# A change to a kernel

A Trainium2 kernel in raw Bass. Each change is traced through the code before it is run; then its result is given, and at the end why.

## The inputs

From the reference program:

~~~python
kernel_name = 'mk_adaln_d2_jaxref_r8_2b1cf7'
~~~

The reference program's inputs, by name, type and shape:

~~~text
L0_attn_query: float32 [4, 1024, 128]
L0_attn_Wq: float32 [128, 128]
L0_attn_bq: float32 [128]
L0_attn_Wk: float32 [128, 128]
L0_attn_bk: float32 [128]
L0_attn_Wv: float32 [128, 128]
L0_attn_bv: float32 [128]
L0_attn_Wo: float32 [128, 128]
L0_attn_bo: float32 [128]
L0_ffn_Wr: float32 [128, 8]
L0_ffn_br: float32 [8]
L0_ffn_W1: float32 [8, 128, 512]
L0_ffn_b1: float32 [8, 512]
L0_ffn_W2: float32 [8, 512, 128]
L0_ffn_b2: float32 [8, 128]
L0_c: float32 [4, 128]
L0_wmod: float32 [128, 768]
L1_attn_Wd_q_w: float32 [128, 64]
L1_attn_Wd_q_b: float32 [64]
L1_attn_Wu_q_w: float32 [64, 128]
L1_attn_Wu_q_b: float32 [128]
L1_attn_Wq_r_w: float32 [64, 128]
L1_attn_Wq_r_b: float32 [128]
L1_attn_Wk_r_w: float32 [128, 128]
L1_attn_Wk_r_b: float32 [128]
L1_attn_Wd_kv_w: float32 [128, 64]
L1_attn_Wd_kv_b: float32 [64]
L1_attn_Wu_k_w: float32 [64, 128]
L1_attn_Wu_k_b: float32 [128]
L1_attn_Wu_v_w: float32 [64, 128]
L1_attn_Wu_v_b: float32 [128]
L1_attn_Wo_w: float32 [128, 128]
L1_attn_Wo_b: float32 [128]
L1_ffn_router_w: float32 [16, 128]
L1_ffn_gate_up_proj: float32 [16, 128, 256]
L1_ffn_down_proj: float32 [16, 128, 128]
L1_ffn_shared_gate_w: float32 [512, 128]
L1_ffn_shared_up_w: float32 [512, 128]
L1_ffn_shared_down_w: float32 [128, 512]
L1_c: float32 [4, 128]
L1_wmod: float32 [128, 768]
~~~

## The kernel

This version passes the check below. Parts that the changes do not touch are left out, as marked.

~~~python
from contextlib import ExitStack
import concourse.bass as bass
import numpy as np
from concourse import mybir
F32, BF16, I32 = mybir.dt.float32, mybir.dt.bfloat16, mybir.dt.int32
ALU = mybir.AluOpType
ACT = mybir.ActivationFunctionType
AX = mybir.AxisListType
P = 128
B, L = 4, 1024
TB = L // P
NT = B * TB
H, HD = 16, 8
# ... lines 14 to 21 left out
SA, CA, GA, SB, CB, GB = range(6)
# ... lines 23 to 30 left out
    def __init__(self, eng, sem, base=0):
        self.eng, self.sem, self.base, self.n = eng, sem, base, 0
# ... lines 33 to 38 left out
class Names:
    turn, halves, lasting = 0, (), ()
# ... lines 41 to 43 left out
        cls.turn, cls.halves, cls.lasting = 0, (free[LASTING:LASTING + HALF], free[LASTING + HALF:]), free[:LASTING]
# ... lines 45 to 57 left out
    def sb(self, name, shape, dt=F32):
        return self.ctx.enter_context(self.nc.sbuf_tensor(self.prefix + name, shape, dt))
    def ps(self, name, shape, dt=F32):
        return self.ctx.enter_context(self.nc.psum_tensor(self.prefix + name, shape, dt))
    def sem(self, name):
        self.sems.append(self.nc.alloc_semaphore(self.prefix + name, next(self.numbers)))
        return self.sems[-1]
def wait_apart(eng, sem, value, least=1):
# ... lines 66 to 77 left out
def bounded_gate_on(eng, link, M, tmp, l, g):
    gv, s, a = M.mod[:, l, :, g * P:(g + 1) * P], tmp[:, 0:B, :], tmp[:, B:2 * B, :]
    link(eng.tensor_scalar(s, gv, 0.0, 2.0, ALU.is_ge, ALU.mult))
    link(eng.tensor_scalar(s, s, -1.0, None, ALU.add))
    link(eng.tensor_tensor(a, s, gv, ALU.mult))
    link(eng.tensor_scalar(a, a, 0.25, None, ALU.max))
    link(eng.tensor_tensor(gv, s, a, ALU.mult))
def variance_and_mean(dve, link, M, tiles, var_ready, sign=1.0):
    st, d, v, mean = M.stats[:, tiles, :], M.ln_d[:, tiles], M.ln_v[:, tiles], M.mean[:, tiles]
    link(dve.tensor_tensor(d, st[:, :, 1], st[:, :, 4], ALU.subtract))
    link(dve.scalar_tensor_tensor(out=v, in0=d, scalar=P / 4.0, in1=d, op0=ALU.mult, op1=ALU.mult))
# ... lines 89 to 93 left out
def turn_order():
# ... lines 95 to 105 stand in the diff
            order += [("xT", b + 2, 0), ("xT", b + 2, 1)]
    return {use: u for u, use in enumerate(order)}
def phase_front(nc, D, M):
    at = turn_order()
    with Names(nc, "fr_") as n:
        ld_c, ld_x, ld_qkv, ld_o, ld_later = n.sem("ld_c"), [n.sem(f"ld_x{b}") for b in range(B)], n.sem("ld_qkv"), n.sem("ld_o"), n.sem("ld_later")
        sig_exp, dve_step, pool_step, sc_ready = n.sem("sig_exp"), n.sem("dve_step"), n.sem("pool_step"), n.sem("sc_ready")
        col_mm, modcol_ready, mod_mm, mod_out, mod_ready = n.sem("col_mm"), n.sem("modcol_ready"), n.sem("mod_mm"), n.sem("mod_out"), n.sem("mod_ready")
        stats_ready, rstd_ready, norm1, norm2_dve, norm2_act = (n.sem("stats_ready"), n.sem("rstd_ready"), n.sem("norm1"),
# ... lines 115 to 124 left out
        psC = [n.ps(f"psC{i}", [P, 512]) for i in range(3)]
        wmod0, cT = n.sb("wmod0", [P, 6 * P]), n.sb("cT", [P, 2, B])
        e, sc, scb0 = n.sb("sig_e", [P, 2, B]), n.sb("silu_c", [P, 2, B]), n.sb("silu_c_bc", [P, B, P])
        tmp = n.sb("tmp", [P, 2 * B, P])
        var_d, nmr = n.sb("var_d", [P, TB]), n.sb("nmr", [P, NT])
        hT, hT2 = n.sb("hT", [P, L]), n.sb("hT2", [P, L])
# ... lines 131 to 138 left out
        ctx, ctxT = n.sb("ctx", [P, TB, P]), n.sb("ctxT", [P, L])
# ... lines 140 to 146 left out
        later = [
            (M.wmod1, D["wmod"][:, 1, :]), (M.wr0, D["wr0"]), (M.br0, D["br0"].partition_broadcast(P)),
            (M.tri, D["tri"]), (M.lane, D["lane"].partition_broadcast(P)), (M.idents, D["idents"].partition_broadcast(P)),
            (M.tiles, D["tiles"].partition_broadcast(P)), (M.pcol, D["pcol"]), (M.ip1, D["ip1"].partition_broadcast(P)),
# ... lines 151 to 162 left out
        with nc.Block() as block:
            @block.sync
            def _(sp):
# ... lines 166 to 185 left out
                sp.wait_ge(ld_later, 16 * (len(later) - EARLY_LOADS))
            @block.gpsimd
            def _(pool):
                link = Link(pool, pool_step)
                def first_rstd(b):
                    pool.wait_ge(var_ready, 1 if b == 0 else 2)
                    pool.tensor_tensor(M.rstd[:, tiles_of(b)], M.ln_v[:, tiles_of(b)], M.half[:, 0:TB], ALU.pow).then_inc(rstd_ready, 1)
                def second_rstd(b):
                    v, mean, r = M.ln_v[:, tiles_of(b)], M.mean[:, tiles_of(b)], M.rstd[:, tiles_of(b)]
                    if b < B - 1:
                        pool.wait_ge(stats_ready, b + 1)
                        st = M.stats[:, tiles_of(b), :]
                        link(pool.tensor_tensor(var_d[:], st[:, :, 1], st[:, :, 4], ALU.subtract))
                        pool.tensor_tensor(mean, st[:, :, 1], st[:, :, 4], ALU.add)
                        link(pool.tensor_tensor(v, var_d[:], var_d[:], ALU.mult))
                        link(pool.tensor_scalar(v, v, P / 4.0, None, ALU.mult))
                        pool.tensor_scalar(mean, mean, 0.5, None, ALU.mult)
                        link(pool.tensor_tensor(v, v, st[:, :, 2], ALU.add))
                        link(pool.tensor_tensor(v, v, st[:, :, 5], ALU.add))
                        link(pool.tensor_scalar(v, v, 1.0 / P, LN_EPS, ALU.mult, ALU.add))
                    else:
                        pool.wait_ge(var_ready, 3)
# ... lines 208 to 218 stand in the diff
                link(pool.tensor_tensor(bog[:], M.bo0[:].unsqueeze(1).to_broadcast([P, B, P]), ga, ALU.mult))
                def add_bias(b):
                    pool.wait_ge(norm1, 2 * b + 2)
                    xb = M.x[:, tiles_of(b), :]
                    pool.tensor_tensor(xb, xb, bog[:, b, :].unsqueeze(1).to_broadcast([P, TB, P]), ALU.add).then_inc(bog_added, 1)
                for b in range(B):
                    add_bias(b)
                cb = M.mod[:, 0, :, CB * P:(CB + 1) * P]
                pool.tensor_scalar(cb, cb, 1.0, None, ALU.add).then_inc(mod_ready, 1)
                for b in range(B):
                    second_rstd(b)
            @block.vector
            def _(dve):
                link = Link(dve, dve_step)
                def stats(tiles):
                    for i in tiles:
# ... lines 235 to 249 left out
                def normalise1(b):
                    dve.wait_ge(rstd_ready, b + 1)
                    for t in range(TB):
                        i = b * TB + t
                        ins = dve.tensor_scalar(M.h[:, i, :], M.x[:, i, :], M.mean[:, i:i + 1], M.rstd[:, i:i + 1], ALU.subtract, ALU.mult)
                        if t % 4 == 3:
                            ins.then_inc(norm1, 1)
                def normalise2(b):
                    dve.wait_ge(rstd_ready, B + b + 1)
# ... lines 259 to 269 left out
                def context(b, g):
                    t0, t1 = groups[g]
# ... lines 272 to 297 left out
                def modulate(b):
                    hb = M.h[:, tiles_of(b), :]
                    dve.wait_ge(mod_ready, 1)
                    dve.wait_ge(t_mm, at["hT", b, 1] + 1)
# ... lines 302 to 304 left out
                def add_output(b, j):
# ... lines 306 to 308 left out
                    dve.tensor_tensor(xj, xj, psC[j][:].rearrange("p (t f) -> p t f", t=4), ALU.add).then_inc(x_added, 1)
# ... lines 310 to 324 left out
                dve.tensor_copy(scb0[:], sc[:, 0, :].unsqueeze(2).to_broadcast([P, B, P])).then_inc(sc_ready, 1)
# ... lines 326 to 334 left out
                variance(slice(TB, NT), first_stats(3))
# ... lines 336 to 342 stand in the diff
                        if b == 0:
                            dve.wait_ge(ld_o, 16 * (len(outer) + EARLY_LOADS))
                        summary(b)
                    if ahead:
                        bias_kv(b + 1, 0)
                        bias_kv(b + 1, 1)
                    if now:
                        for g in range(NG):
                            context(b, g)
                    if ahead:
                        bias_kv(b + 1, 2)
                        bias_kv(b + 1, 3)
# ... lines 355 to 367 stand in the diff
                        add_output(b, 1)
# ... lines 369 to 376 left out
            def _(act):
# ... lines 378 to 395 left out
                def turn_context(b, j):
                    ps = turned("ctxT", b, j)
                    if b >= 1:
                        act.wait_ge(o_mm, 2 * (b - 1) + j + 1)
                    act.activation(ctxT[:, cols[j]], ps[:], ACT.Copy).then_inc(t_out, 1)
                def keep_logits(b):
                    ps = turned("logits", b, 0)
                    act.activation(M.lg0[:, tiles_of(b), :].rearrange("p t e -> p (t e)"), ps[:, 0:TB * E0], ACT.Copy).then_inc(t_out, 1)
# ... lines 404 to 418 left out
                def normalise2(b):
                    act.wait_ge(rstd_ready, B + b + 1)
# ... lines 421 to 426 left out
                def modulation(u):
                    b, (c0, c1) = mod_parts(u)
                    act.wait_ge(mod_mm, u + 1)
                    act.activation(M.mod[:, 0, b, c0:c1], psC[u % 3][:, 0:c1 - c0], ACT.Copy).then_inc(mod_out, 1)
# ... lines 431 to 437 left out
                for b in range(-1, B + 1):
                    now, ahead = 0 <= b < B, b + 1 < B
# ... lines 440 to 456 stand in the diff
                        turn_hT(b + 2, 0)
                        turn_hT(b + 2, 1)
            @block.tensor
            def _(pe):
# ... lines 461 to 465 left out
                def turn(kind, b, j):
                    ps = bank(kind, b, j)
                    for t in range(4):
                        i = 4 * j + t
                        if kind == "ctxT":
                            if t == 0:
                                pe.wait_ge(ctx_ready, NG * b + (2 if j == 0 else 3))
                            src = ctx[:, i, :]
                        else:
                            if t == 0 and kind == "xT":
                                pe.wait_ge(norm1, 2 * b + j + 1)
                            elif t == 0:
                                pe.wait_ge(norm2_act if j else norm2_dve, b + 1)
                            src = M.h[:, b * TB + i, :]
                        mm = pe.transpose(ps[:, t * P:(t + 1) * P], src, M.ident[:])
                    mm.then_inc(t_mm, 1)
                def logits(b):
                    ps = bank("logits", b, 0)
                    pe.wait_ge(t_out, at["hT", b, 1] + 1)
# ... lines 485 to 487 left out
                def queries(b, j):
                    k = 2 * b + j
                    pe.wait_ge(t_out, at["xT", b, j] + 1)
                    if k >= 1:
                        pe.wait_ge(q_act, k)
                    pe.matmul(psQ[:], M.wq0[:], hT[:, cols[j]], start=True, stop=True).then_inc(q_mm, 1)
# ... lines 494 to 514 left out
                def numerators(b, g):
# ... lines 516 to 523 left out
                    t0, t1 = groups[g]
# ... lines 525 to 527 left out
                def output(b, j):
                    if b == 0 and j == 0:
                        pe.wait_ge(wog_ready, 1)
                    pe.wait_ge(t_out, at["ctxT", b, j] + 1)
# ... lines 532 to 542 left out
                for u in range(2 * B):
                    b, (c0, c1) = mod_parts(u)
                    if u >= 3:
                        pe.wait_ge(mod_out, u - 2)
                    pe.matmul(psC[u % 3][:, 0:c1 - c0], scb0[:, b, :], wmod0[:, c0:c1], start=True, stop=True).then_inc(mod_mm, 1)
# ... lines 548 to 552 left out
                for b in range(-1, B + 1):
                    now, ahead = 0 <= b < B, b + 1 < B
# ... lines 555 to 559 left out
                    if now:
                        for g in range(NG):
                            numerators(b, g)
                    if ahead:
# ... lines 564 to 579 stand in the diff
                        logits(b - 1)
                    if b + 2 < B:
                        turn("xT", b + 2, 0)
                        turn("xT", b + 2, 1)
class Dispatch:
    def __init__(self, n, M, E, NS, psR, psN, psI, ohlo):
        self.M, self.E, self.NS, self.psR, self.psN, self.psI, self.ohlo = M, E, NS, psR, psN, psI, ohlo
# ... lines 587 to 591 left out
        self.t1, self.oh = n.sb("t1", [P, NT, E]), n.sb("oh", [P, NT, E], BF16)
# ... lines 593 to 609 left out
        link(dve.scalar_tensor_tensor(out=self.t1[:], in0=hit[:], scalar=-64.0,
                                      in1=self.per_expert(self.M.idents[:, 0:self.E]), op0=ALU.mult, op1=ALU.add))
        link(dve.tensor_reduce(self.first[:], self.t1[:], AX.X, ALU.min))
    def choose(self, dve, link):
        dve.tensor_tensor(self.oh[:], self.t1[:], self.per_tile(self.first[:]), ALU.is_equal).then_inc(self.oh_ready, 1)
# ... lines 615 to 633 left out
        link(dve.scalar_tensor_tensor(out=self.t1[:], in0=self.per_expert(self.starts[:]), scalar=float(P),
                                      in1=self.psR[:, 0:NT * self.E].rearrange("p (t e) -> p t e", e=self.E),
                                      op0=ALU.mult, op1=ALU.add))
# ... lines 637 to 640 left out
    def tiles(self, dve, link):
        M, NS = self.M, self.NS
        link(dve.tensor_scalar(self.hii[:], M.slot[:], P.bit_length() - 1, None, ALU.arith_shift_right))
        link(dve.tensor_copy(self.hif[:], self.hii[:]))
        link(dve.scalar_tensor_tensor(out=self.lof[:], in0=self.hif[:], scalar=-float(P), in1=self.posf[:],
                                      op0=ALU.mult, op1=ALU.add))
# ... lines 647 to 658 left out
    def owners(self, dve, link):
        NS = self.NS
# ... lines 661 to 665 left out
    def sources(self, dve, link):
        NS = self.NS
        dve.wait_ge(self.inv_mm, 1)
        link(dve.tensor_scalar(self.tile_row[:], self.psI[:, NS:2 * NS], float(P), -float(P), ALU.mult, ALU.add))
        link(dve.scalar_tensor_tensor(out=self.tile_row[:], in0=self.tile_row[:], scalar=0.0, in1=self.psI[:, 0:NS],
                                      op0=ALU.max, op1=ALU.add))
# ... lines 672 to 690 left out
GT = 4
LAG_T, LAG_Y = 3, 4
RING = 4
WINDOW = 3
def phase_ffn0(nc, D, M):
    E, NS = E0, NS0
    with Names(nc, "f0_") as n:
# ... lines 698 to 700 left out
        mod_mm, mod_out = n.sem("mod_mm"), n.sem("mod_out")
        got = [n.sem(f"got{i}") for i in range(NS // GT)]
# ... lines 703 to 715 left out
        tmp = n.sb("tmp", [P, 2 * B, P])
# ... lines 717 to 721 left out
        with nc.Block() as block:
# ... lines 723 to 731 left out
            def _(pool):
# ... lines 733 to 759 stand in the diff
            def _(act):
                def modulated(b):
                    act.wait_ge(mod_mm, b + 1)
                    act.activation(M.mod[:, 1, b, :], mod_ps[b % 2][:, 0:6 * P], ACT.Copy).then_inc(mod_out, 1)
                act.wait_ge(shifted, 1)
                act.activation(disp.t1[:], disp.t1[:], ACT.Exp).then_inc(exp_done, 1)
                for b in range(B):
                    modulated(b)
                for k in range(NS + LAG_T):
                    q = k // GT
                    if k < NS and k % GT == 0:
# ... lines 771 to 773 left out
                        act.activation(xT[q % 2][:].rearrange("p t e -> p (t e)"), psX[q % 2][:], ACT.Copy).then_inc(xT_ready, 1)
# ... lines 775 to 781 left out
            def _(dve):
# ... lines 783 to 785 left out
                dve.tensor_tensor(disp.t1[:], lg[:], disp.per_tile(disp.first[:]), ALU.subtract).then_inc(shifted, 1)
# ... lines 787 to 891 left out
NGRP = B * H // QUAD
KC = L // P
# ... lines 894 to 899 left out
VC = QUAD * (HD + 1)
STORES = (3, 4)
# ... lines 902 to 906 left out
def load_group(sp, M, g, a):
# ... lines 908 to 911 left out
    sp.dma_start(M.V[a][:, :, 0:VC], M.v_rows[g]).then_inc(M.group_in[a], 16)
def declare_heads(M, n):
    M.Q = [n.sb(f"Q{i}", [P, 2, L], BF16) for i in range(NBUF)]
    M.K = [n.sb(f"K{i}", [P, 2, L], BF16) for i in range(NBUF)]
    M.V = [n.sb(f"V{i}", [P, KC, VC + VW], F32) for i in range(NBUF)]
    M.mx = [n.sb(f"mx{i}", [P, QUAD, 4]) for i in range(2)]
    M.mr = n.sb("mr", [P, QUAD * 4])
    M.mp = n.sb("mp", [P, P // (QUAD * 4), QUAD * 4], BF16)
# ... lines 920 to 922 left out
    return 0 if v == 0 else score_at((v - 1) * KC + TURN, QUAD - 1) + 1
# ... lines 924 to 933 stand in the diff
        gathered = [n.sem(f"gathered{i}") for i in range(NM)]
# ... lines 935 to 938 left out
        full_ready, part1, rest1, part2, part3 = ([n.sem(f"{x}{q}") for q in "qk"] for x in ("full_ready", "part1_", "rest1_", "part2_", "part3_"))
        qk_stored, v_stored = M.qk_stored, M.v_stored
        ones, nmr, bvs = n.sb("ones", [MROWS, L], BF16), n.sb("nmr", [P, NT]), n.sb("bvs", [P, P])
        late = [M.attn[:, u, :] for u in range(BORROWED, 2 * NGRP)]
        rope, weighed = M.attn[:, BORROWED:BORROWED + 4, :].rearrange("p (a c) t -> p a (c t)", a=2), \
            M.attn[:, BORROWED + 4:BORROWED + 6, :].rearrange("p c (t e) -> p (c t) e", e=P)
# ... lines 945 to 952 stand in the diff
        psT, psC = psA[1][:, 0:512], psA[1][:, 512:1024]
# ... lines 954 to 965 left out
        def store(eng, b, qk):
            eng.wait_ge(part3[qk], 2 * b + 2)
# ... lines 968 to 974 stand in the diff
# ... lines 975 to 981 left out
                for b in range(B):
                    if b == 1:
                        for qk in range(2):
                            sp.wait_ge(qk_stored[qk], 16 * STORES[qk])
                        sp.wait_ge(v_stored, 16 * 4)
                        for a in range(NBUF):
# ... lines 988 to 994 stand in the diff
# ... lines 995 to 1004 left out
                for v in range(NUNITS):
                    maxima(v)
                    if v == 0:
                        for qk in range(2):
                            sp.wait_ge(M.qk_stored[qk], 16 * STORES[qk] * B)
                        sp.wait_ge(M.v_stored, 16 * 4 * B)
                    g = v // 2 + 2
                    if v % 2 == 0 and NBUF <= g < NGRP:
                        sp.wait_ge(pv_done, 2 * GSTEPS * (g - NBUF + 1))
# ... lines 1014 to 1016 left out
# ... lines 1017 to 1029 stand in the diff
                def half(m):
# ... lines 1031 to 1060 stand in the diff
                    if v >= 1:
# ... lines 1062 to 1066 left out
                    link(pool.tensor_tensor(mr[:], mr[:], mp[:, 0, :], ALU.subtract))
                    link(pool.tensor_tensor(mp[:, 1, :], mr[:], zero, ALU.add))
                    pool.tensor_tensor(mp[:, 2, :], mr[:], mp[:, 1, :], ALU.subtract).then_inc(m_split, 1)
            @block.vector
# ... lines 1071 to 1080 stand in the diff
                    link(ins)
                    xb = M.x[:, t0:t1, :]
                    link(dve.tensor_tensor(xb, xb, weighed[:, t0 % TB:t0 % TB + w, :], ALU.add))
                    for i in range(t0, t1):
                        ins = dve.bn_stats(M.stats[:, i, :], M.x[:, i, :])
                    st, d, v, mean = M.stats[:, t0:t1, :], M.ln_d[:, t0:t1], M.ln_v[:, t0:t1], M.mean[:, t0:t1]
                    link(ins)
                    dve.tensor_tensor(mean, st[:, :, 1], st[:, :, 4], ALU.add)
                    link(dve.tensor_tensor(d, st[:, :, 1], st[:, :, 4], ALU.subtract))
                    dve.tensor_scalar(mean, mean, -0.5, None, ALU.mult)
                    link(dve.scalar_tensor_tensor(out=v, in0=d, scalar=P / 4.0, in1=d, op0=ALU.mult, op1=ALU.mult))
                    link(dve.tensor_tensor(v, v, st[:, :, 2], ALU.add))
                    link(dve.tensor_tensor(v, v, st[:, :, 5], ALU.add))
                    dve.tensor_scalar(v, v, 1.0 / P, LN_EPS, ALU.mult, ALU.add).then_inc(var_ready, 1)
                def rotate(m, qk):
                    u, a, s = psR[qk]
                    bu, j = 1 + 3 * qk, slice((m % 2) * 512, (m % 2) * 512 + 512)
                    dve.wait_ge((u_mm, k_mm)[qk], m + 1)
                    dve.scalar_tensor_tensor(out=ras[qk], in0=a, scalar=M.bcol1[:, bu + 1:bu + 2], in1=rope[:, 0, j],
                                             op0=ALU.add, op1=ALU.mult).then_inc(dve_step, 1)
                    link.n += 1
                    link(dve.scalar_tensor_tensor(out=rbs[qk], in0=s, scalar=M.bcol1[:, bu + 2:bu + 3], in1=rope[:, 1, j],
                                                  op0=ALU.add, op1=ALU.mult))
                def whole(m, qk):
                    u, bu = psR[qk][0], 1 + 3 * qk
                    link(dve.tensor_tensor(ras[qk], ras[qk], rbs[qk], ALU.add))
                    if m >= 1:
                        dve.wait_ge(rest1[qk], m)
# ... lines 1109 to 1115 stand in the diff
                dve.tensor_tensor(M.bo1[:], M.bo1[:], psR[1][0][:, 0:P], ALU.add).then_inc(bv_ready, 1)
                combine(0)
                combine(1)
                dve.wait_ge(ld, 16)
                for m in range(NM):
# ... lines 1121 to 1135 stand in the diff
                    for t in range(2):
# ... lines 1137 to 1140 left out
                        dve.tensor_reduce(mx[v % 2][:, h, qt:qt + 1], psA[t][:], AX.X, ALU.max).then_inc(a_max, 1)
# ... lines 1142 to 1148 stand in the diff
                        i = 4 * m + t
                        ins = act.activation(xn[m % 2][:, t, :], M.x[:, i, :], ACT.Identity, bias=nmr[:, i:i + 1], scale=M.rstd[:, i:i + 1])
                    ins.then_inc(xn_ready, 1)
                def modulated(m):
# ... lines 1153 to 1155 left out
                    act.activation(hT[m % 2], psT, ACT.Identity, bias=M.modcol[:, 1, 0, m // 2:m // 2 + 1],
                                   scale=M.modcol[:, 1, 1, m // 2:m // 2 + 1]).then_inc(hT_ready, 1)
                def reduced(m):
                    act.wait_ge(ct_mm, m + 1)
# ... lines 1160 to 1177 stand in the diff
                reduced(0)
                for m in range(NM):
                    if m + 1 < NM:
                        modulated(m + 1)
                    values(m)
# ... lines 1183 to 1191 stand in the diff
                    if v >= 1:
                        act.wait_ge(m_stored, 16 * v)
# ... lines 1194 to 1199 stand in the diff
                    if s >= 2:
# ... lines 1201 to 1212 left out
            def _(pe):
                def turn(m):
                    pe.wait_ge(xn_ready, m + 1)
                    if m >= 1:
                        pe.wait_ge(ct_ready, m)
                    for t in range(4):
                        mm = pe.transpose(psT[:, t * P:(t + 1) * P], xn[m % 2][:, t, :], M.ident[:])
                    mm.then_inc(xn_T, 1)
                def reduce(m):
                    pe.wait_ge(hT_ready, m + 1)
                    pe.matmul(psT, M.wd1[:], hT[m % 2], start=True, stop=True).then_inc(ct_mm, 1)
# ... lines 1224 to 1269 left out
                def turn(v):
                    k = turn_at(v)
                    if k >= 3:
                        pe.wait_ge(s_out, k - 2)
                    pe.wait_ge(m_split, v + 1)
                    pe.transpose(psS[k % 3][:].bitcast(BF16)[:, 0:P], mp[:].rearrange("p c m -> p (c m)"),
                                 M.identb[:]).then_inc(s_mm, 1)
# ... lines 1277 to 1316 left out
def phase_output1(nc, D, M):
    with Names(nc, "o1_") as n:
        num_T, ctx_ready, ctx_T, ctxT_ready = n.sem("num_T"), n.sem("ctx_ready"), n.sem("ctx_T"), n.sem("ctxT_ready")
        o_mm, added, wog_ready, pool_step, dve_step = n.sem("o_mm"), n.sem("added"), n.sem("wog_ready"), n.sem("pool_step"), n.sem("dve_step")
        bog_added, stats_ready, rstd_ready = n.sem("bog_added"), n.sem("stats_ready"), n.sem("rstd_ready")
        var_d = n.sb("var_d", [P, TB])
        psN = [n.ps(f"psN{i}", [P, 1024]) for i in range(2)]
        psC = [n.ps(f"psC{i}", [P, 512]) for i in range(2)]
# ... lines 1325 to 1329 left out
        ctxT = [n.sb(f"ctxT{i}", [P, 2 * P]) for i in range(2)]
        with nc.Block() as block:
            @block.gpsimd
            def _(pool):
                link = Link(pool, pool_step)
                def rstd(b):
                    tiles = slice(b * TB, (b + 1) * TB)
                    st, v, mean, r = M.stats[:, tiles, :], M.ln_v[:, tiles], M.mean[:, tiles], M.rstd[:, tiles]
                    pool.wait_ge(stats_ready, b + 1)
                    link(pool.tensor_tensor(var_d[:], st[:, :, 1], st[:, :, 4], ALU.subtract))
                    pool.tensor_tensor(mean, st[:, :, 1], st[:, :, 4], ALU.add)
                    link(pool.tensor_tensor(v, var_d[:], var_d[:], ALU.mult))
                    link(pool.tensor_scalar(v, v, P / 4.0, None, ALU.mult))
                    pool.tensor_scalar(mean, mean, -0.5, None, ALU.mult)
                    link(pool.tensor_tensor(v, v, st[:, :, 2], ALU.add))
                    link(pool.tensor_tensor(v, v, st[:, :, 5], ALU.add))
                    link(pool.tensor_scalar(v, v, 1.0 / P, LN_EPS, ALU.mult, ALU.add))
                    link(pool.tensor_tensor(r, v, M.half[:, tiles], ALU.pow))
                    pool.tensor_tensor(M.nmr[:, tiles], mean, r, ALU.mult).then_inc(rstd_ready, 1)
# ... lines 1349 to 1436 left out
        self.M, self.banks = M, banks
# ... lines 1438 to 1451 left out
        M, c, f = self.M, k // FCS, k % FCS
# ... lines 1453 to 1497 left out
        M = self.M
# ... lines 1499 to 1506 left out
def phase_ffn1(nc, D, M):
    E, NS, NC = E1, NS1, 2 * B
    with Names(nc, "f1_") as n:
        var_ready, rstd_ready = n.sem("var_ready"), n.sem("rstd_ready")
# ... lines 1511 to 1515 left out
        got = [n.sem(f"got{i}") for i in range(WINDOW + 1)]
# ... lines 1517 to 1520 left out
        gathered = [n.sem(f"gathered{i}") for i in range(WINDOW + 1)]
# ... lines 1522 to 1541 left out
        with nc.Block() as block:
# ... lines 1543 to 1743 left out
            def _(pe):
                def turn(b):
                    for j in range(2):
                        if b == B - 2:
                            pe.wait_ge(norm_act, 1)
                        elif b == B - 1:
                            pe.wait_ge(norm_dve, j + 1)
                            if j == 1:
                                pe.wait_ge(norm_act, 2)
                        if b >= 1:
                            pe.wait_ge(hT_ready, 2 * (b - 1) + j + 1)
                        for t in range(4):
                            mm = pe.transpose(psT[j][:, t * P:(t + 1) * P], M.h[:, b * TB + 4 * j + t, :], M.ident[:])
                        mm.then_inc(h_T, 1)
# ... lines 1758 to 1837 left out
def program(nc, D, out):
    D["out"] = out
    Names.start(nc)
    with Names(nc) as M:
        declare(nc, M)
        with Names(nc) as rows:
            M.h = rows.sb("h", [P, NT, P])
            with Names(nc) as heads:
                declare_heads(M, heads)
                M.qk_stored, M.v_stored = [M.sem(f"qk_stored{i}") for i in range(2)], M.sem("v_stored")
                M.group_in = [M.sem(f"group_in{i}") for i in range(NBUF)]
                with Names(nc) as layer0:
                    declare_experts0(M, layer0)
                    M.wmod1, M.scb1 = layer0.sb("wmod1", [P, 6 * P]), layer0.sb("scb1", [P, B, P])
# ... lines 1852 to 1855 left out
                    M.attn = attended.sb("attn", [P, NGRP * 2, 512])
# ... lines 1857 to 1862 left out
def declare(nc, M):
    M.x = M.sb("x", [P, NT, P])
    M.stats = M.sb("stats", [P, NT, 6])
    M.ln_d, M.ln_v = M.sb("ln_d", [P, NT]), M.sb("ln_v", [P, NT])
    M.mean, M.rstd, M.half = M.sb("mean", [P, NT]), M.sb("rstd", [P, NT]), M.sb("half", [P, NT])
    M.mod = M.sb("mod", [P, 2, B, 6 * P])
    M.modcol = M.sb("modcol", [P, 2, 4, B])
    M.trib, M.onesb, M.laneb = M.sb("trib", [P, P], BF16), M.sb("onesb", [P, P], BF16), M.sb("laneb", [P, P], BF16)
    M.nmr = M.sb("nmr_l1", [P, NT])
    M.gate, M.zeros = M.sb("gate", [P, NT]), M.sb("zeros", [P, P])
    M.slot, M.expert = M.sb("slot", [P, NT], I32), M.sb("expert", [1, NS1], I32)
    M.result1 = nc.dram_tensor("result1", [NS1 * P, P], F32).ap()
    M.hrows0 = nc.dram_tensor("hrows0", [NT * P, P], F32).ap()
    M.result0 = nc.dram_tensor("result0", [NS0 * P, P], F32).ap()
    M.gidx = M.sb("gidx", [P, NS1], I32)
    M.lane, M.pcol, M.ip1 = M.sb("lane", [P, P]), M.sb("pcol", [P, 1]), M.sb("ip1", [P, NT])
    M.h_stored = M.sem("h_stored")
    M.qk_rows = [nc.dram_tensor(f"{x}_rows", [B * H, KROWS, L], BF16).ap() for x in "qk"]
    M.v_rows = nc.dram_tensor("v_rows", [NGRP, P, KC, VC], F32).ap()
    M.m_rows = nc.dram_tensor("m_rows", [2, MROWS * QUAD * 4, P], BF16).ap()
    M.ident, M.identb = M.sb("ident", [P, P]), M.sb("identb", [P, P], BF16)
    M.wq0, M.wkv0, M.wo0 = M.sb("wq0", [P, P]), M.sb("wkv0", [P, 2 * P]), M.sb("wo0", [P, P])
    M.bq0, M.bkv0, M.bo0 = M.sb("bq0", [P, 1]), M.sb("bkv0", [P, 2 * P]), M.sb("bo0", [P, P])
    M.blockmask, M.headmask = M.sb("blockmask", [P, P]), M.sb("headmask", [P, H])
    M.tri = M.sb("tri", [P, P])
    M.idents, M.tiles = M.sb("idents", [P, E1]), M.sb("tiles", [P, NS1])
    M.wr0, M.br0 = M.sb("wr0", [P, E0]), M.sb("br0", [P, E0])
    M.wd1, M.wuq1, M.wukv1, M.wkr1 = (M.sb("wd1", [P, 2 * DR]), M.sb("wuq1", [P, 3 * P]),
                                      M.sb("wukv1", [P, 2 * P]), M.sb("wkr1", [P, 2 * P]))
    M.bcol1 = M.sb("bcol1", [P, 8])
    M.wo1, M.bo1 = M.sb("wo1", [P, P]), M.sb("bo1", [P, P])
    M.wr1 = M.sb("wr1", [P, E1])
def declare_experts0(M, n):
    M.w10, M.w20 = n.sb("w10", [P, E0, F0]), n.sb("w20", [P, E0, FC0, P])
    M.b10, M.b20 = n.sb("b10", [P, E0, F0]), n.sb("b20", [P, E0, P])
def declare_experts1(M, n):
    M.wgu1, M.wdn1 = n.sb("wgu1", [P, E1, 2 * F1]), n.sb("wdn1", [P, E1, P])
    M.wsg1, M.wsd1 = n.sb("wsg1", [P, 2 * FS]), n.sb("wsd1", [P, FCS, P])
# ... lines 1901 to 1959 left out
~~~

## The check

Each version is built for the chip and then run in the instruction-level simulator with its race detector on. The run must end, and the outputs must be finite and agree with the reference within bounds. A version can fail by a data race, a semaphore race, a deadlock, NaN or inf, wrong values, a read of memory that it has not written, or a refusal by the build. The simulator fills memory that was never written with NaN and refuses most reads of bytes that still belong to an earlier tile.

## Change 1, to the kernel above

~~~diff
--- before.py
+++ after.py
@@ -95,11 +95,9 @@
     order = [("xT", 0, 0), ("xT", 0, 1)]
     for b in range(-1, B + 1):
         if 0 <= b < B:
-            order.append(("ctxT", b, 0))
+            order += [("ctxT", b, 0), ("ctxT", b, 1)]
         if 0 <= b - 1:
             order += [("hT", b - 1, 0), ("hT", b - 1, 1)]
-        if 0 <= b < B:
-            order.append(("ctxT", b, 1))
         if 0 <= b - 1:
             order.append(("logits", b - 1, 0))
         if b + 2 < B:
@@ -208,11 +206,10 @@
                     link(pool.tensor_tensor(r, v, M.half[:, 0:TB], ALU.pow))
                     link(pool.tensor_tensor(nmr[:, tiles_of(b)], mean, r, ALU.mult))
                     pool.tensor_scalar(nmr[:, tiles_of(b)], nmr[:, tiles_of(b)], -1.0, None, ALU.mult).then_inc(rstd_ready, 1)
-                first_rstd(0)
+                for b in range(B):
+                    first_rstd(b)
                 pool.wait_ge(mod_out, 2 * B)
                 bounded_gate_on(pool, link, M, tmp, 0, GA)
-                for b in range(1, B):
-                    first_rstd(b)
                 pool.wait_ge(ld_o, 16 * (len(outer) + EARLY_LOADS))
                 ga = M.mod[:, 0, :, GA * P:(GA + 1) * P]
                 pool.tensor_tensor(wog[:], M.wo0[:].unsqueeze(1).to_broadcast([P, B, P]), ga, ALU.mult).then_inc(wog_ready, 1)
@@ -336,7 +333,6 @@
                 dve.tensor_copy(M.scb1[:], sc[:, 1, :].unsqueeze(2).to_broadcast([P, B, P]))
                 dve.tensor_copy(M.sc1[:], sc[:, 1, :])
                 dve.tensor_copy(M.identb[:], M.ident[:])
-                normalise1(1)
                 for b in range(-1, B + 1):
                     now, ahead = 0 <= b < B, b + 1 < B
                     if now:
@@ -355,13 +351,11 @@
                         positive_k(b + 1, 0)
                     if b >= 1:
                         normalise2(b - 1)
-                    if b == -1:
-                        normalise1(2)
+                    if b + 2 < B:
+                        normalise1(b + 2)
                     if ahead:
                         positive_q(b + 1)
                         positive_k(b + 1, 1)
-                    if b == -1:
-                        normalise1(3)
                     if now:
                         add_output(b, 0)
                         second_stats(b, 0)
@@ -440,17 +434,18 @@
                     if ahead:
                         exponent_k(b + 1, 0)
                         exponent_q(b + 1, 0)
+                    if now:
+                        turn_context(b, 0)
+                    if ahead:
                         exponent_k(b + 1, 1)
                         exponent_q(b + 1, 1)
+                    if now:
+                        turn_context(b, 1)
                     if b >= 1:
                         normalise2(b - 1)
-                    if now:
-                        turn_context(b, 0)
                     if b >= 1:
                         turn_hT2(b - 1, 0)
                         turn_hT2(b - 1, 1)
-                    if now:
-                        turn_context(b, 1)
                     if b >= 1:
                         keep_logits(b - 1)
                     if b + 2 < B:
@@ -564,16 +559,17 @@
                         queries(b + 1, 0)
                         keys(b + 1, 2)
                         keys(b + 1, 3)
-                        queries(b + 1, 1)
                     if now:
                         turn("ctxT", b, 0)
-                    if b >= 1:
-                        turn("hT", b - 1, 0)
-                        turn("hT", b - 1, 1)
+                    if ahead:
+                        queries(b + 1, 1)
                     if now:
                         turn("ctxT", b, 1)
                         output(b, 0)
                         output(b, 1)
+                    if b >= 1:
+                        turn("hT", b - 1, 0)
+                        turn("hT", b - 1, 1)
                     if b >= 1:
                         if b == 1:
                             pe.wait_ge(ld_o, 16 * (len(outer) + EARLY_LOADS))
@@ -733,27 +729,22 @@
                 link = Link(pool, pool_step)
                 pool.wait_ge(M.h_stored, 16 * B)
                 pool.wait_ge(disp.idx_ready, 1)
-                def later_gates(q):
-                    if q == WINDOW + 1:
-                        bounded_gate_on(pool, link, M, tmp, 0, GB)
-                        pool.wait_ge(mod_out, B)
-                    if q == WINDOW + 2:
-                        cb = M.mod[:, 1, :, CB * P:(CB + 1) * P]
-                        link(pool.tensor_scalar(cb, cb, 1.0, None, ALU.add))
-                        bounded_gate_on(pool, link, M, tmp, 1, GA)
-                    if q == WINDOW + 3:
-                        bounded_gate_on(pool, link, M, tmp, 1, GB)
                 for k in range(NS):
                     q = k // GT
                     if k % GT == 0:
-                        if q == 2:
-                            pool.wait_ge(got[1], 16 * GT)
-                        later_gates(q)
+                        if q >= 2 and q % 2 == 0:
+                            pool.wait_ge(got[q - 1], 16 * GT)
                         if q >= WINDOW:
                             pool.wait_ge(x_T, q - WINDOW + 1)
                     pool.indirect_dma_start(
                         out=row_tile(k), out_offset=None, in_=M.hrows0[:, :],
                         in_offset=bass.IndirectOffsetOnAxis(ap=M.gidx[:, k:k + 1], axis=0)).then_inc(got[q], 16)
+                bounded_gate_on(pool, link, M, tmp, 0, GB)
+                pool.wait_ge(mod_out, B)
+                cb = M.mod[:, 1, :, CB * P:(CB + 1) * P]
+                link(pool.tensor_scalar(cb, cb, 1.0, None, ALU.add))
+                bounded_gate_on(pool, link, M, tmp, 1, GA)
+                bounded_gate_on(pool, link, M, tmp, 1, GB)
                 for s in got:
                     pool.wait_ge(s, 16 * GT)
             @block.scalar
@@ -924,10 +915,7 @@
 def head_at(s, j):
     return (1, 3, 0, 2)[j] if s + AHEAD < NSTEPS else (1, 0, 3, 2)[j]
 def phase_project_attention1(nc, D, M):
-    NM = 2 * B
-    pieces = [(0, 4), (4, 8)] + [(b * TB, (b + 1) * TB) for b in range(1, B)]
-    piece_of = [0, 1] + [1 + m // 2 for m in range(2, NM)]
-    AHEAD_TILES, BORROWED = 16, 12
+    NM, BORROWED = 2 * B, 3
     with Names(nc, "p1_") as n:
         ld, ld_ones, ones_set = n.sem("ld_rope"), n.sem("ld_ones"), n.sem("ones_set")
         dve_step, pool_step, var_ready, rstd_ready = n.sem("dve_step"), n.sem("pool_step"), n.sem("var_ready"), n.sem("rstd_ready")
@@ -945,8 +933,12 @@
         xn = [late[6 + i].rearrange("p (t e) -> p t e", e=P) for i in range(2)]
         hT, ctT, ras, rbs = late[8:10], late[10:12], late[12:14], late[14:16]
         full, rest = M.attn[:, BORROWED + 16:BORROWED + 18, :], M.attn[:, BORROWED + 18:BORROWED + 20, :]
-        parts = [n.sb(f"part{i}", [P, 2, L], BF16) for i in range(3)]
-        vout = n.sb("vout", [P, TB, H, HD + 1])
+        parts = [[n.sb(f"part{i}", [P, 2, L], BF16)[:] for i in range(3)],
+                 [M.attn[:, BORROWED + u:BORROWED + u + 2, :].rearrange("p c t -> p (c t)").bitcast(BF16).rearrange("p (k t) -> p k t", k=2)
+                  for u in (20, 22, 24)]]
+        VCOLS = TB * H * (HD + 1)
+        vout = [n.sb("vout", [P, TB, H, HD + 1])[:],
+                M.attn[:, BORROWED + 26:BORROWED + 29, :].rearrange("p c t -> p (c t)")[:, 0:VCOLS].rearrange("p (t h d) -> p t h d", t=TB, h=H)]
         psA = [n.ps(f"psA{i}", [P, L]) for i in range(2)]
         psS = [n.ps(f"psS{i}", [P, 512]) for i in range(3)]
         acc = n.ps("acc", [P, 512])
@@ -968,7 +960,7 @@
             blocks = M.qk_rows[qk][b * H:(b + 1) * H, :, :].rearrange("h (d c) t -> (h d) c t", d=HD)
             for part, c0, step, count in RUNS[qk]:
                 eng.dma_start(blocks[:, c0:c0 + step * (count - 1) + 1:step, :],
-                              parts[part][:, qk, :].unsqueeze(1).to_broadcast([P, count, L])).then_inc(qk_stored[qk], 16)
+                              parts[b % 2][part][:, qk, :].unsqueeze(1).to_broadcast([P, count, L])).then_inc(qk_stored[qk], 16)
         with nc.Block() as block:
             @block.sync
             def _(sp):
@@ -988,7 +980,7 @@
                             load_group(sp, M, a, a)
                     sp.wait_ge(v_out, 2 * b + 2)
                     for q in range(4):
-                        sp.dma_start(M.v_rows[b * 4 + q], vout[:, :, 4 * q:4 * q + 4, :].rearrange("p t h c -> p t (h c)")).then_inc(v_stored, 16)
+                        sp.dma_start(M.v_rows[b * 4 + q], vout[b % 2][:, :, 4 * q:4 * q + 4, :].rearrange("p t h c -> p t (h c)")).then_inc(v_stored, 16)
                     store(sp, b, 0)
                     store(sp, b, 1)
                 def maxima(v):
@@ -1017,13 +1009,15 @@
             @block.gpsimd
             def _(pool):
                 link = Link(pool, pool_step)
-                def gather(t0, t1):
-                    for i in range(t0, t1):
+                def gather(c):
+                    if c >= 1:
+                        pool.wait_ge(gathered[c - 1], 64)
+                    for i in range(4 * c, 4 * c + 4):
                         pool.indirect_dma_start(
                             out=M.h[:, i, :], out_offset=None, in_=M.result0[:, :],
-                            in_offset=bass.IndirectOffsetOnAxis(ap=M.slot[:, i:i + 1], axis=0)).then_inc(gathered[i // 4], 16)
+                            in_offset=bass.IndirectOffsetOnAxis(ap=M.slot[:, i:i + 1], axis=0)).then_inc(gathered[c], 16)
                 def rstd(c):
-                    tiles = slice(*pieces[c])
+                    tiles = slice(4 * c, 4 * c + 4)
                     pool.wait_ge(var_ready, c + 1)
                     link(pool.tensor_tensor(M.rstd[:, tiles], M.ln_v[:, tiles], M.half[:, tiles], ALU.pow))
                     pool.tensor_tensor(nmr[:, tiles], M.mean[:, tiles], M.rstd[:, tiles], ALU.mult).then_inc(rstd_ready, 1)
@@ -1031,30 +1025,26 @@
                     j = slice((m % 2) * 512, (m % 2) * 512 + 512)
                     pool.wait_ge(rest1[0], m + 1)
                     pool.wait_ge(part2[0], m + 1)
-                    pool.tensor_tensor(parts[2][:, 0, j], rest[:, 0, :], parts[1][:, 0, j], ALU.subtract).then_inc(part3[0], 1)
+                    pool.tensor_tensor(parts[m // 2 % 2][2][:, 0, j], rest[:, 0, :], parts[m // 2 % 2][1][:, 0, j], ALU.subtract).then_inc(part3[0], 1)
                     pool.wait_ge(full_ready[1], m + 1)
                     pool.wait_ge(part1[1], m + 1)
                     if m >= 1:
                         pool.wait_ge(part3[1], m)
-                    pool.tensor_tensor(rest[:, 1, :], full[:, 1, :], parts[0][:, 1, j], ALU.subtract).then_inc(rest1[1], 1)
+                    pool.tensor_tensor(rest[:, 1, :], full[:, 1, :], parts[m // 2 % 2][0][:, 1, j], ALU.subtract).then_inc(rest1[1], 1)
                     pool.wait_ge(part2[1], m + 1)
-                    pool.tensor_tensor(parts[2][:, 1, j], rest[:, 1, :], parts[1][:, 1, j], ALU.subtract).then_inc(part3[1], 1)
-                gather(0, 4)
-                pool.wait_ge(gathered[0], 64)
-                gather(4, 8)
+                    pool.tensor_tensor(parts[m // 2 % 2][2][:, 1, j], rest[:, 1, :], parts[m // 2 % 2][1][:, 1, j], ALU.subtract).then_inc(part3[1], 1)
+                gather(0)
+                gather(1)
                 rstd(0)
+                gather(2)
                 rstd(1)
-                pool.wait_ge(gathered[1], 64)
-                gather(8, AHEAD_TILES)
-                rstd(2)
+                gather(3)
                 for m in range(NM):
-                    later = AHEAD_TILES + 4 * m
-                    if later < NT:
-                        pool.wait_ge(gathered[later // 4 - 1], 64)
-                        gather(later, later + 4)
-                    if m % 2 == 1 and m // 2 + 3 < len(pieces):
-                        rstd(m // 2 + 3)
+                    if m + 2 < NM:
+                        rstd(m + 2)
                     half(m)
+                    if m + 4 < NM:
+                        gather(m + 4)
                 link = Link(pool, at_step)
                 for v in range(NUNITS):
                     pool.wait_ge(a_max, 2 * KC * (v + 1))
@@ -1071,10 +1061,9 @@
             def _(dve):
                 link = Link(dve, dve_step)
                 def combine(c):
-                    t0, t1 = pieces[c]
-                    b, w = t0 // TB, t1 - t0
-                    for r in range(t0 // 4, t1 // 4):
-                        dve.wait_ge(gathered[r], 64)
+                    t0, t1, w = 4 * c, 4 * c + 4, 4
+                    b = t0 // TB
+                    dve.wait_ge(gathered[c], 64)
                     for i in range(t0, t1):
                         ins = dve.scalar_tensor_tensor(out=weighed[:, i % TB, :], in0=M.h[:, i, :], scalar=M.gate[:, i:i + 1],
                                                        in1=M.mod[:, 0, b, GB * P:(GB + 1) * P], op0=ALU.mult, op1=ALU.mult)
@@ -1109,7 +1098,8 @@
                         dve.wait_ge(part1[qk], m)
                     dve.scalar_tensor_tensor(out=full[:, qk, :], in0=u, scalar=M.bcol1[:, bu:bu + 1], in1=ras[qk],
                                              op0=ALU.add, op1=ALU.add).then_inc(full_ready[qk], 1)
-                dve.memset(vout[:, :, :, HD:HD + 1], 1.0)
+                for v in vout:
+                    dve.memset(v[:, :, :, HD:HD + 1], 1.0)
                 dve.memset(ones[:], 1.0).then_inc(ones_set, 1)
                 dve.tensor_copy(bvs[:], M.bcol1[:, 7:8].to_broadcast([P, P])).then_inc(bv_ready, 1)
                 dve.wait_ge(bias_mm, 1)
@@ -1121,15 +1111,13 @@
                     j = slice((m % 2) * 512, (m % 2) * 512 + 512)
                     rotate(m, 0)
                     whole(m, 0)
-                    if m == 0:
-                        combine(2)
-                    elif m % 2 == 1 and m // 2 + 3 < len(pieces):
-                        combine(m // 2 + 3)
-                    rotate(m, 1)
+                    if m + 2 < NM:
+                        combine(m + 2)
                     dve.wait_ge(part1[0], m + 1)
                     if m >= 1:
                         dve.wait_ge(part3[0], m)
-                    dve.tensor_tensor(rest[:, 0, :], full[:, 0, :], parts[0][:, 0, j], ALU.subtract).then_inc(rest1[0], 1)
+                    dve.tensor_tensor(rest[:, 0, :], full[:, 0, :], parts[m // 2 % 2][0][:, 0, j], ALU.subtract).then_inc(rest1[0], 1)
+                    rotate(m, 1)
                     whole(m, 1)
                 for s in range(NSTEPS):
                     v, w = s // KC, s % KC
@@ -1142,7 +1130,7 @@
             @block.scalar
             def _(act):
                 def normalise(m):
-                    act.wait_ge(rstd_ready, piece_of[m] + 1)
+                    act.wait_ge(rstd_ready, m + 1)
                     if m >= 2:
                         act.wait_ge(xn_T, m - 1)
                     for t in range(4):
@@ -1160,18 +1148,20 @@
                     act.activation(ctT[m % 2], psT, ACT.Identity, bias=M.bcol1[:, 0:1]).then_inc(ct_ready, 1)
                 def values(m):
                     act.wait_ge(v_mm, m + 1)
-                    if m % 2 == 0 and m >= 2:
-                        act.wait_ge(v_stored, 64 * (m // 2))
-                    act.activation(vout[:, 4 * (m % 2):4 * (m % 2) + 4, :, 0:HD], psC.rearrange("p (t h d) -> p t h d", t=4, h=H),
+                    if m % 2 == 0 and m >= 4:
+                        act.wait_ge(v_stored, 64 * (m // 2 - 1))
+                    act.activation(vout[m // 2 % 2][:, 4 * (m % 2):4 * (m % 2) + 4, :, 0:HD], psC.rearrange("p (t h d) -> p t h d", t=4, h=H),
                                    ACT.Copy).then_inc(v_out, 1)
                 def split(m, qk):
                     j = slice((m % 2) * 512, (m % 2) * 512 + 512)
                     act.wait_ge(full_ready[qk], m + 1)
-                    if m % 2 == 0 and m >= 2:
-                        act.wait_ge(qk_stored[qk], 16 * STORES[qk] * (m // 2))
-                    act.activation(parts[0][:, qk, j], full[:, qk, :], ACT.Copy).then_inc(part1[qk], 1)
+                    if m % 2 == 0 and m >= 4:
+                        act.wait_ge(qk_stored[qk], 16 * STORES[qk] * (m // 2 - 1))
+                    act.activation(parts[m // 2 % 2][0][:, qk, j], full[:, qk, :], ACT.Copy).then_inc(part1[qk], 1)
+                def second(m, qk):
+                    j = slice((m % 2) * 512, (m % 2) * 512 + 512)
                     act.wait_ge(rest1[qk], m + 1)
-                    act.activation(parts[1][:, qk, j], rest[:, qk, :], ACT.Copy).then_inc(part2[qk], 1)
+                    act.activation(parts[m // 2 % 2][1][:, qk, j], rest[:, qk, :], ACT.Copy).then_inc(part2[qk], 1)
                 normalise(0)
                 modulated(0)
                 normalise(1)
@@ -1183,9 +1173,11 @@
                     if m + 1 < NM:
                         reduced(m + 1)
                     split(m, 0)
+                    second(m, 0)
                     if m + 2 < NM:
                         normalise(m + 2)
                     split(m, 1)
+                    second(m, 1)
                 def turned(v):
                     k = turn_at(v)
                     act.wait_ge(s_mm, k + 1)
@@ -1194,6 +1186,10 @@
                     act.activation(mT[:], psS[k % 3][:].bitcast(BF16)[0:MROWS * QUAD * 4, 0:P], ACT.Copy).then_inc(s_out, 1)
                 def evacuate(u):
                     act.wait_ge(pv_done, 2 * KC * (u + 1))
+                    if u == BORROWED:
+                        for qk in range(2):
+                            act.wait_ge(qk_stored[qk], 16 * STORES[qk] * B)
+                        act.wait_ge(v_stored, 64 * B)
                     act.activation(M.attn[:, u, :], acc[:], ACT.Copy).then_inc(acc_out, 1)
                 turned(0)
                 for s in range(NSTEPS):
~~~

### Trace

1. The hunks, in order.
 - turn_order: both ctxT uses come before the hT uses of b-1.
 - front pool: all first_rstd calls precede the mod_out wait and gate GA.
 - front DVE: normalise1(1) before the loop is removed. normalise1(2) and normalise1(3) at b = -1 are replaced by normalise1(b + 2) after normalise2(b - 1). Semaphores norm1 and rstd_ready.
 - front ACT and PE: turn_context, exponents, queries, outputs and hT turns are reordered (t_mm, t_out).
 - ffn0 pool: the gates move behind the gathers, and got waits change.
 - project1: BORROWED goes from 12 to 3, pieces become four tiles each, parts and vout are doubled inside M.attn, and the gathers, combine, store waits, split/second and evacuate change.

2. Turn order. For b = 1 the list gives ctxT 0, ctxT 1, hT(0) 0, hT(0) 1, logits(0), xT(3) 0, xT(3) 1. PE issues `turn("ctxT", b, 0)`, `turn("ctxT", b, 1)`, the outputs, the two hT turns, logits and xT. ACT issues turn_context 0, turn_context 1, turn_hT2 twice, keep_logits and turn_hT. All three agree, and at b = -1 only xT(1) appears. The queries(b + 1, 1) call sits between the ctxT turns on PE. It waits for `t_out, at["xT", b, j] + 1`, a use from the previous trip, and for q_act >= k, which ACT gives at exponent_q(b + 1, 0), issued before turn_context(b, 0). No cycle shows there; the bodies of the exponents are left out.

3. first_rstd. Batch 0 waits var_ready 1 and the rest wait var_ready 2. DVE runs `variance(slice(TB, NT), first_stats(3))` before its main loop. Does holding back gate GA behind it block that? Pool's GA work feeds wog and bog, which that call does not print as a need. After four calls rstd_ready is 4.

4. normalise1 on DVE. Each call adds two to norm1: `if t % 4 == 3: ins.then_inc(norm1, 1)` over eight tiles. Batch 0 is normalised before the loop (its call is in left-out lines; xT(0) depends on it). By hand with B = 4: b = -1 runs normalise1(1), norm1 = 4. b = 0 runs normalise1(2), norm1 = 6. b = 1 would run normalise1(3), norm1 = 8, but only after `normalise2(b - 1)`, that is normalise2(0). PE's own turns of xT(b + 2) come late enough in each trip to match. What else consumes norm1?

5. Pool consumes it. `pool.wait_ge(norm1, 2 * b + 2)` stands in add_bias, and the unchanged code is `for b in range(B): add_bias(b)`, then the CB add, then `for b in range(B): second_rstd(b)`. The waits are 2, 4, 6 and 8. The first three are met by the end of DVE's trip b = 0. add_bias(3) needs 8, which only normalise1(3) supplies.

6. Can DVE reach normalise1(3)? In trip b = 1 it first enters normalise2(0), whose first line is `dve.wait_ge(rstd_ready, B + b + 1)`, here 5. The printed increments of rstd_ready are one per first_rstd, total 4, and one at the end of each second_rstd, on the line `...ALU.mult).then_inc(rstd_ready, 1)`. The fifth is second_rstd(0), behind add_bias(3) in pool's instruction stream. A sequencer does not pass a blocked wait. So pool waits at norm1 = 6 for 8, DVE waits at rstd_ready = 4 for 5, and each holds the other's increment.

7. Is there an escape? The old code called normalise1(3) at b = -1, so norm1 reached 8 before normalise2(0); that call is deleted by the hunk and not put before normalise2. A stray call of normalise1(3) in unseen lines would have been a double normalisation in the passing kernel and is not shown. Both engines are in-order, so timing does not matter. The cycle holds on every schedule. ACT's normalise2 waits for the same rstd_ready and is stuck as well.

8. ffn0 pool. Gathers with q >= WINDOW wait for x_T; got[q - 1] is waited at even q. mod_out >= B comes from ACT's modulated calls, issued before its loop, so the later gates can proceed. The gates follow the gathers on pool, and nothing printed needs them sooner.

9. project1 space. BORROWED + 29 = 32 = 2 * NGRP units. Parts take units 20 to 25: two units are 1024 fp32, or 2048 BF16, which matches [2, 1024]. VCOLS = 8 * 16 * 9 = 1152, under 1536. No overlap with rope, weighed, xn, hT, ctT, ras, rbs, full or rest. Evacuation at u = 3 waits for all stores before overwriting them.

10. project1 store waits. At m = 6 ACT waits `v_stored, 64 * (m // 2 - 1)` = 128. SP issues batch 2's stores once v_out reaches 6, after values(5), and between batches 1 and 2 no printed wait covers batch 1's completion. Batch 2's increments can help to fill 128. The Trainium skill's DMA page warns that two DMAs in flight sharing a semaphore can meet such a wait early. The same holds for qk_stored. At m = 4 the b == 1 waits on SP keep batch 0 apart, so that trip is clean. This is a semaphore race in principle, but it lies in a later phase.

11. Ranking. The cycle between add_bias(3) and normalise2(0) lies in the first phase and is certain. The shared v_stored count in the projection phase is reached only if the front phase ends, which it cannot. The forecast is a hang in phase_front, with DVE at rstd_ready 5 and pool at norm1 8.

Verdict before the run: it deadlocks (chance of passing: 3 in 100).

### Result

The version deadlocked.

~~~text
DeadlockException: Deadlock detected!
simulate(): machine quiescent with 25 timeline(s) still parked — deadlock:
  core 0 I-1012: parked on SemWait { wait: SyncWait { sync_type: semaphore, id: 136, ant_name: Some("fr_norm2_dve"), wait_mode: sem_ge_imm, wait_value: Some(1), wait_reg: None }, receive_overhead_ns: 29 }
  core 0 I-129: parked on SemWait { wait: SyncWait { sync_type: semaphore, id: 135, ant_name: Some("fr_norm1"), wait_mode: sem_ge_imm, wait_value: Some(8), wait_reg: None }, receive_overhead_ns: 35 }
[cut]
~~~

## Trying a fix

Steps 5 and 6 found it: fr_norm1 wait 8 is add_bias(3), and fr_norm2_dve wait 1 is PE behind normalise2(0); the message is cut. normalise1(b + 2) must precede normalise2(b - 1). Step 10's shared counts also need SP to await each earlier batch's stores.

~~~diff
--- before.py
+++ after.py
@@ -350,8 +350,8 @@
                         bias_kv(b + 1, 3)
                         positive_k(b + 1, 0)
+                    if b + 2 < B:
+                        normalise1(b + 2)
                     if b >= 1:
                         normalise2(b - 1)
-                    if b + 2 < B:
-                        normalise1(b + 2)
                     if ahead:
                         positive_q(b + 1)
@@ -973,8 +973,9 @@
                 sp.wait_ge(ld_ones, 16 * 4 * NBUF)
                 for b in range(B):
+                    if b >= 1:
+                        for qk in range(2):
+                            sp.wait_ge(qk_stored[qk], 16 * STORES[qk] * b)
+                        sp.wait_ge(v_stored, 16 * 4 * b)
                     if b == 1:
-                        for qk in range(2):
-                            sp.wait_ge(qk_stored[qk], 16 * STORES[qk])
-                        sp.wait_ge(v_stored, 16 * 4)
                         for a in range(NBUF):
                             load_group(sp, M, a, a)
~~~

norm1 reaches 8 before DVE waits for rstd_ready 5, so add_bias(3) and second_rstd(0) can run. SP issues batch 2 only after v_stored is 128 and both qk_stored counts cover two batches, so later increments follow the counted ones. The buffers stay doubled and no space is added. The remaining risk is a fault in the left-out waits around the reordered turns or borrowed units, which the hang hid. Chance of passing: 73 in 100.

The patched version passed the check.

The pass confirms that the hang is gone. It does not prove the SP waits, which no run tested alone, and nothing ran on a chip. "must precede" is too strong: the printed cycle would also break if pool ran `second_rstd(0)` before `add_bias(3)`. The lines that raise `stats_ready`, on which `second_rstd(0)` waits, are left out. The DVE reorder cures the cycle: it keeps `normalise1(3)` in trip b = 1 and gives up only its place behind `normalise2(0)`. With the shared counts kept and ACT's waits at m = 6 as they are, the SP wait at b = 2 is needed; at b = 3 it is extra order and stops batch 3's stores from overlapping batch 2's.

## Why change 1 failed

The deciding rule comes from the code: each stream issues in program order, and a wait needs an increment that can still be issued. Before the change, `normalise1(3)` ran at b = -1, ahead of every `normalise2`. The Trainium skill's debugging page lists an unsatisfiable set of semaphore waits as a cause of hangs, so a chip would hang too.

The trace in hindsight. Steps 5 and 6 decided it, and both hold. The result confirms the wait at 8; the parked vector wait is not in the visible message.

Step 2 rested partly on left-out exponent bodies, and steps 4 and 7 on the absence of another `normalise1` call in left-out lines. Step 9's "units 20 to 25" are offsets from `BORROWED`, that is units 23 to 28 of `M.attn`; its finding of no overlap stands.

Step 10's second fault was not reached in the failing run, and no run showed it alone. By the printed lines it is real at m = 6: batch 2's increments are ordered neither after ACT's wait nor after batch 1's increments, which that wait counts. The patched version orders them after batch 1's. Batch 3's stores needed no new wait, since they follow `v_out` and `part3` counts of 8, which come after ACT's waits at m = 6.

To carry over. When a producer call is moved later in one engine's unrolled loop, find every wait on its semaphore in the other engines. Then check whether the waits now standing in front of the producer need something issued behind those waits.
